# A change to a kernel

A Trainium2 kernel in Tile. Each change is traced through the code before it is run; then its result is given, and at the end why.

## The inputs

From the reference program:

~~~python
kernel_name = 'mk_conv_seq_d2_conv_nchw128_9ff37a'
~~~

The reference program's inputs, by name, type and shape:

~~~text
x: float32 [16, 128, 56, 56]
L0_conv_pos_w: float32 [128, 1, 3, 3]
L0_conv_pos_b: float32 [128]
L0_conv_ln1_g: float32 [128]
L0_conv_ln1_b: float32 [128]
L0_conv_qkv_w: float32 [128, 384]
L0_conv_qkv_b: float32 [384]
L0_conv_lepe_w: float32 [128, 1, 5, 5]
L0_conv_lepe_b: float32 [128]
L0_conv_wo_w: float32 [128, 128]
L0_conv_wo_b: float32 [128]
L0_conv_ln2_g: float32 [128]
L0_conv_ln2_b: float32 [128]
L0_conv_mlp_w1: float32 [128, 384]
L0_conv_mlp_b1: float32 [384]
L0_conv_mlp_w2: float32 [384, 128]
L0_conv_mlp_b2: float32 [128]
L1_conv_conv_w: float32 [128, 128, 3, 3]
L1_conv_conv_b: float32 [128]
L1_conv_gn_w: float32 [128]
L1_conv_gn_b: float32 [128]
L1_conv_in_proj_w: float32 [64, 16]
L1_conv_conv1d_w: float32 [32, 1, 4]
L1_conv_conv1d_b: float32 [32]
L1_conv_x_proj_w: float32 [33, 32]
L1_conv_dt_proj_w: float32 [32, 1]
L1_conv_dt_proj_b: float32 [32]
L1_conv_A_log: float32 [32, 16]
L1_conv_D: float32 [32]
L1_conv_out_proj_w: float32 [16, 32]
~~~

## The kernel

This version passes the check below. Lines that stand in the diff are not repeated here, as marked.

~~~python
from contextlib import ExitStack
from functools import partial
import numpy as np
import concourse.bass as bass
import concourse.tile as tile
# ... lines 6 to 11 stand in the diff
AX = mybir.AxisListType
PSUM = bass.MemoryType.PSUM
P = 128
H = W = 56
HW = H * W
WIN = 7
NW = WIN * WIN
WP = 64
BLK = 448
NBLK = HW // BLK
SEQS = 5
NSEQ = 25
HEADS = 4
HD = 32
TOPK = 4
HID = 384
SCALE = P ** -0.5
LN_EPS = 1e-6
GN_EPS = 1e-5
EXP_LN = "natural_log_exp_and_others"
_PERM = np.concatenate([np.arange(0, P, 2), np.arange(1, P, 2)])
def _vectors(cols):
    return np.ascontiguousarray(np.stack(cols, axis=1))
def _layer0_arrays(w):
    c = np.ascontiguousarray
    head = np.arange(P) // HD
    qkv = w["qkv_w"][_PERM].reshape(P, 3, P)
    qkv_b = w["qkv_b"].reshape(3, P)
    cols = np.zeros((P, 4, P), np.float32)
    bias = np.zeros((4, P), np.float32)
    for s in range(2):
        own = head % 2 == s
        cols[:, s, own] = qkv[:, 0, own]
        bias[s, own] = qkv_b[0, own]
    cols[:, 2:] = qkv[:, 1:]
    bias[2:] = qkv_b[1:]
    vec = [w["pos_b"][_PERM], w["ln1_g"][_PERM], w["ln1_b"][_PERM], w["lepe_b"], w["wo_b"][_PERM]]
    vec += [w["ln2_g"][_PERM], w["ln2_b"][_PERM], w["mlp_b2"][_PERM], *bias, *w["mlp_b1"].reshape(3, P)]
    return {
        "a_pos": c(w["pos_w"][_PERM].reshape(P, 9)),
        "a_lepe": c(w["lepe_w"].reshape(P, 25)),
        "a_qkv": cols,
        "a_wo": c(w["wo_w"][:, _PERM]),
        "a_w1": c(w["mlp_w1"][_PERM].reshape(P, 3, P)),
        "a_w2": c(w["mlp_w2"][:, _PERM].reshape(3, P, P).transpose(1, 0, 2)),
        "a_vec": _vectors(vec),
    }
def _layer0_constants():
    mean = np.full((P, P), 1.0 / P, np.float32)
    return {"k_ident": np.eye(P, dtype=np.float32), "k_mean": mean, "k_centre": np.eye(P, dtype=np.float32) - mean}
def _layer1_arrays(w):
    cw = w["conv_w"][_PERM][:, _PERM]
    conv = cw.transpose(1, 2, 3, 0).reshape(P, 9, P)
    inp = w["in_proj_w"]
    kern = w["conv1d_w"][:, 0, :]
    wx = np.zeros((8, 16, 8, 32), np.float32)
    kx = np.zeros((8, 16, 8, 32), np.float32)
    wz = np.zeros((8, 16, 8, 32), np.float32)
    for l in range(8):
        wz[l, :, l, :] = inp[32:].T
        for k in range(4):
            src = l - 3 + k
            if src >= 0:
                wx[src, :, l, :] = inp[:32].T
                kx[src, :, l, :] = kern[:, k][None, :]
    xp = w["x_proj_w"]
    wp = np.zeros((4, 32, 2, 4, 32), np.float32)
    wo = np.zeros((4, 32, 4, 16), np.float32)
    for l in range(4):
# ... lines 81 to 88 stand in the diff
        "b_wx": wx.reshape(P, 256),
        "b_kx": kx.reshape(P, 256),
        "b_wz": wz.reshape(P, 256),
        "b_wp": wp.reshape(P, 256),
        "b_wo": wo.reshape(P, 64),
        "b_vec": _vectors(vec),
        "b_row": c(np.broadcast_to(row, (P, row.size))),
    }
# ... lines 97 to 103 stand in the diff
    return t
def _act_set(tc, name):
    tc.keep_in_program_order(tc.nc.scalar.preload_act_table_set(name))
@with_exitstack
def layer0(ctx: ExitStack, tc: tile.TileContext, x, t, x1):
    nc = tc.nc
    NB = x.shape[0]
    xv = x.rearrange("b (c two) h w -> b two c h w", two=2)
    cst = ctx.enter_context(tc.tile_pool(name="l0c", bufs=1))
    w1 = ctx.enter_context(tc.tile_pool(name="l0w1", bufs=1))
    w2 = ctx.enter_context(tc.tile_pool(name="l0w2", bufs=2))
    w4 = ctx.enter_context(tc.tile_pool(name="l0w4", bufs=6))
    ps_g = ctx.enter_context(tc.tile_pool(name="l0pg", bufs=3, space=PSUM))
    ps_s = ctx.enter_context(tc.tile_pool(name="l0ps", bufs=2, space=PSUM))
    ps_o = ctx.enter_context(tc.tile_pool(name="l0po", bufs=1, space=PSUM))
    pos = _load(nc, cst, t["a_pos"], "pos")
    lep = _load(nc, cst, t["a_lepe"], "lep")
    wqkv = _load(nc, cst, t["a_qkv"], "wqkv")
    wo = _load(nc, cst, t["a_wo"], "wo0")
    wm1 = _load(nc, cst, t["a_w1"], "wm1")
    wm2 = _load(nc, cst, t["a_w2"], "wm2")
    vec = _load(nc, cst, t["a_vec"], "vec0")
    ident = _load(nc, cst, t["k_ident"], "ident0")
    mean = _load(nc, cst, t["k_mean"], "mean")
    centre = _load(nc, cst, t["k_centre"], "centre")
    pos_b, ln1_g, ln1_b, lepe_b, wo_b, ln2_g, ln2_b, mlp_b2 = (vec[:, i : i + 1] for i in range(8))
    bias = cst.tile([P, 7], F32, tag="bias", name="bias")
    pb = ps_g.tile([P, 7], F32, tag="g", name="pb")
    for i in range(7):
        w, b = (wqkv[:, i, :], ln1_b) if i < 4 else (wm1[:, i - 4, :], ln2_b)
        nc.tensor.matmul(pb[:, i : i + 1], lhsT=w, rhs=b, start=True, stop=True)
    nc.vector.tensor_add(bias, pb, vec[:, 8:15])
    nc.vector.tensor_scalar_mul(bias[:, 0:2], bias[:, 0:2], SCALE)
    nc.vector.tensor_scalar_mul(wqkv, wqkv, ln1_g)
    nc.vector.tensor_scalar_mul(wm1, wm1, ln2_g)
    nc.vector.tensor_scalar_add(pos[:, 4:5], pos[:, 4:5], 1.0)
    eps = cst.tile([P, 1], F32, tag="eps0", name="eps0")
    nc.vector.memset(eps, LN_EPS)
    xpad = cst.tile([P, H + 2, W + 2], F32, tag="xpad", name="xpad")
    nc.gpsimd.memset(xpad, 0.0)
    vpad = cst.tile([P, H + 4, W + 4], F32, tag="vpad", name="vpad")
    nc.gpsimd.memset(vpad, 0.0)
    def load(b):
        for two in range(2):
            nc.sync.dma_start(xpad[64 * two : 64 * two + 64, 1 : H + 1, 1 : W + 1], xv[b, two])
    def depthwise(out, padded, i, weight, size, offset):
        out = out.rearrange("c (h w) -> c h w", w=W)
        def step(k):
            dy, dx = divmod(k, size)
            src = padded[:, 8 * i + dy : 8 * i + dy + 8, dx : dx + W]
            if k == 0:
                nc.vector.tensor_scalar(out, src, weight[:, 0:1], offset, ALU.mult, ALU.add)
            else:
                nc.vector.scalar_tensor_tensor(out, src, weight[:, k : k + 1], out, ALU.mult, ALU.add)
        return [partial(step, k) for k in range(size * size)]
    def position(b, xh):
        steps = []
        for i in range(NBLK):
            steps.append(depthwise(xh[:, i * BLK : (i + 1) * BLK], xpad, i, pos, 3, pos_b))
        return steps
    def normed(n, src, out, windows):
        pc = ps_g.tile([P, BLK], F32, tag="g", name=f"pc_{n}")
        nc.tensor.matmul(pc, lhsT=centre, rhs=src, start=True, stop=True)
        sq = w2.tile([P, BLK], F32, tag="sq", name=f"sq_{n}")
        nc.scalar.activation(sq, pc, AF.Square)
        pv = ps_g.tile([P, BLK], F32, tag="g", name=f"pvar_{n}")
        nc.tensor.matmul(pv, lhsT=mean, rhs=sq, start=True, stop=True)
        rstd = w2.tile([P, BLK], F32, tag="rstd", name=f"rstd_{n}")
        nc.scalar.activation(rstd, pv, AF.Ln, bias=eps)
        nc.scalar.activation(rstd, rstd, AF.Exp, scale=-0.5)
        if windows:
            by_row = "c (r w x) -> c w r x"
            nc.vector.tensor_mul(
                out.rearrange("c (w r x) -> c w r x", w=WIN, r=8),
                pc.rearrange(by_row, r=8, w=WIN),
                rstd.rearrange(by_row, r=8, w=WIN),
            )
        else:
            nc.vector.tensor_mul(out, pc, rstd)
    def project(b, xh, q, kv):
        for i in range(NBLK):
            n = f"{b}_{i}"
            y = w2.tile([P, BLK], F32, tag="y1", name=f"y1_{n}")
            normed(f"1_{n}", xh[:, i * BLK : (i + 1) * BLK], y, True)
            wins = slice(WIN * i, WIN * i + WIN)
            for s in range(4):
                pq = ps_g.tile([P, BLK], F32, tag="g", name=f"pq_{n}_{s}")
                nc.tensor.matmul(pq, lhsT=wqkv[:, s, :], rhs=y, start=True, stop=True)
                src = pq.rearrange("c (w p) -> c w p", p=WP)
                if s < 2:
                    nc.scalar.activation(q[:, wins, s, :], src, AF.Identity, bias=bias[:, s : s + 1], scale=SCALE)
                else:
                    nc.vector.tensor_scalar_add(kv[:, wins, s - 2, :], src, bias[:, s : s + 1])
            nc.gpsimd.tensor_copy(
                vpad[:, 8 * i + 2 : 8 * i + 10, 2 : W + 2].rearrange("c r (w x) -> c w r x", x=8),
                kv[:, wins, 1, :].rearrange("c w (r x) -> c w r x", x=8),
            )
    def route(b, q, kv):
        qs = w1.tile([P, NW], F32, tag="qs", name=f"qs_{b}")
        ks = w1.tile([P, NW], F32, tag="ks", name=f"ks_{b}")
        nc.vector.tensor_reduce(qs, q.rearrange("c w s p -> c w (s p)"), AX.X, ALU.add)
        nc.vector.tensor_reduce(ks, kv[:, :, 0, :], AX.X, ALU.add)
        pl = ps_g.tile([NW, NW], F32, tag="g", name=f"pl_{b}")
        nc.tensor.matmul(pl, lhsT=qs, rhs=ks, start=True, stop=True)
        logits = w1.tile([NW, NW], F32, tag="logits", name=f"logits_{b}")
        nc.vector.tensor_copy(logits, pl)
        top = w1.tile([NW, 8], F32, tag="top", name=f"top_{b}")
        ix = w2.tile([NW, 8], U32, tag="ix", name=f"ix_{b}")
        nc.vector.max(top, logits)
        nc.vector.max_index(ix, top, logits)
        nc.vector.tensor_scalar_min(ix, ix, NW - 1)
        return ix
    def gather(n, w, kv, ix):
        sel = w4.tile([P, 2, TOPK, WP], F32, tag="sel", name=f"sel_{n}")
        _, vs = nc.values_load_multi_w_load_instructions(
            ix[w : w + 1, 0:TOPK], engines=(mybir.EngineType.SP,), min_val=0, max_val=NW - 1,
            skip_runtime_bounds_check_because="the indices are at most 48",
        )
        for j in range(TOPK):
            nc.sync.dma_start(sel[:, :, j, :], kv[:, bass.ds(vs[j], 1), :, :].rearrange("c o s p -> c (o s) p"))
        return sel
    def scores(n, w, q, sel):
        ps = ps_s.tile([P, 2, 512], F32, tag="s", name=f"ps_{n}")
        for p in range(2):
            rows = slice(64 * p, 64 * p + 64)
            nc.tensor.matmul(
                ps[:, p, 0:256], lhsT=q[rows, w, :, :].rearrange("c s p -> c (s p)"), rhs=sel[rows, 0, :, :],
                start=True, stop=True,
            )
        pv = ps_g.tile([P, 2, P], F32, tag="g", name=f"pvt_{n}")
        for h in range(2):
            nc.tensor.transpose(pv[:, h, :], sel[:, 1, 2 * h : 2 * h + 2, :].rearrange("c j p -> c (j p)"), ident)
        v = w2.tile([P, 2, P], F32, tag="v", name=f"v_{n}")
        nc.scalar.copy(v, pv)
        st = w2.tile([P, 3, 2], F32, tag="sst", name=f"sst_{n}")
        nc.vector.tensor_reduce(st[:, 0, :], ps[:, :, 0:256], AX.X, ALU.max, negate=True)
        e = w2.tile([P, 2, 256], F32, tag="e", name=f"e_{n}")
        for p in range(2):
            nc.scalar.activation(
                e[:, p, :], ps[:, p, 0:256], AF.Exp, bias=st[:, 0, p : p + 1], accum_out=st[:, 1, p : p + 1]
            )
        nc.vector.reciprocal(st[:, 2, :], st[:, 1, :])
        diag = w2.tile([P, 2, P], F32, tag="diag", name=f"diag_{n}")
        for p in range(2):
            nc.gpsimd.tensor_scalar_mul(diag[:, p, :], ident, st[:, 2, p : p + 1])
        return e, diag, v
    def attend(n, e, diag, v, out):
        pt = ps_g.tile([P, 2, 2, P], F32, tag="g", name=f"ptt_{n}")
        for p in range(2):
            for h in range(2):
                nc.tensor.matmul(
                    pt[:, p, h, :], lhsT=e[:, p, h * P : (h + 1) * P], rhs=diag[:, p, :], start=True, stop=True
                )
        at = w2.tile([P, 2, 2, P], F32, tag="att", name=f"att_{n}")
        nc.scalar.copy(at, pt)
        for head in range(HEADS):
            p, s = divmod(head, 2)
            rows = slice(HD * head, HD * head + HD)
            for h in range(2):
                nc.tensor.matmul(
                    out[rows], lhsT=v[:, h, rows], rhs=at[:, p, h, s * WP : (s + 1) * WP],
                    start=(h == 0), stop=(h == 1),
                )
    def project_out(b, i, po, lepe, xh, y2):
        n = f"{b}_{i}"
        o = w2.tile([P, BLK], F32, tag="o", name=f"o_{n}")
        nc.vector.tensor_add(
            o.rearrange("c (r w x) -> c r w x", r=8, w=WIN),
            po.rearrange("c (w r x) -> c r w x", w=WIN, r=8),
            lepe.rearrange("c (r w x) -> c r w x", r=8, w=WIN),
        )
        pw = ps_g.tile([P, BLK], F32, tag="g", name=f"pw_{n}")
        nc.tensor.matmul(pw, lhsT=wo, rhs=o, start=True, stop=True)
        blk = slice(i * BLK, (i + 1) * BLK)
        nc.vector.scalar_tensor_tensor(xh[:, blk], pw, wo_b, xh[:, blk], ALU.add, ALU.add)
        normed(f"2_{n}", xh[:, blk], y2[:, blk], False)
    def mlp(b, xh, y2):
        for i in range(NBLK):
            n = f"{b}_{i}"
            blk = slice(i * BLK, (i + 1) * BLK)
            hid = w2.tile([P, 3, BLK], F32, tag="hid", name=f"hid_{n}")
            for s in range(3):
                ph = ps_g.tile([P, BLK], F32, tag="g", name=f"ph_{n}_{s}")
                nc.tensor.matmul(ph, lhsT=wm1[:, s, :], rhs=y2[:, blk], start=True, stop=True)
                nc.scalar.activation(hid[:, s, :], ph, AF.Gelu, bias=bias[:, 4 + s : 5 + s])
            pm = ps_g.tile([P, BLK], F32, tag="g", name=f"pmlp_{n}")
            for s in range(3):
                nc.tensor.matmul(pm, lhsT=wm2[:, s, :], rhs=hid[:, s, :], start=(s == 0), stop=(s == 2))
            r = w2.tile([P, BLK], F32, tag="r", name=f"r_{n}")
            nc.vector.scalar_tensor_tensor(r, pm, mlp_b2, xh[:, blk], ALU.add, ALU.add)
            nc.sync.dma_start(x1[b][:, blk], r)
    load(0)
    xh = w2.tile([P, HW], F32, tag="xh", name="xh_0")
    for steps in position(0, xh):
        for step in steps:
            step()
    for b in range(NB):
        _act_set(tc, EXP_LN)
        q = w1.tile([P, NW, 2, WP], F32, tag="q", name=f"q_{b}")
        kv = w1.tile([P, NW, 2, WP], F32, tag="kv", name=f"kv_{b}")
        project(b, xh, q, kv)
        ix = route(b, q, kv)
        lepes = [w1.tile([P, BLK], F32, tag="lepe", name=f"lepe_{b}_0", bufs=3)]
        for step in depthwise(lepes[0], vpad, 0, lep, 5, lepe_b):
            step()
        nxt, positions = None, None
        if b + 1 < NB:
            load(b + 1)
            nxt = w2.tile([P, HW], F32, tag="xh", name=f"xh_{b + 1}")
            positions = position(b + 1, nxt)
        y2 = w1.tile([P, HW], F32, tag="y2", name=f"y2_{b}")
        held = None
        for w in range(NW):
            i, c = divmod(w, WIN)
            if c == 0:
                fill = []
                if i + 1 < WIN:
                    lepes.append(w1.tile([P, BLK], F32, tag="lepe", name=f"lepe_{b}_{i + 1}", bufs=3))
                    fill += depthwise(lepes[i + 1], vpad, i + 1, lep, 5, lepe_b)
                if positions:
                    fill += positions[i]
                share = -(-len(fill) // WIN)
            n = f"{b}_{w}"
            now = scores(n, w, q, gather(n, w, kv, ix))
            for step in fill[c * share : (c + 1) * share]:
                step()
            if held:
                attend(*held)
                if c == 0:
                    project_out(b, i - 1, po, lepes[i - 1], xh, y2)
            if c == 0:
                po = ps_o.tile([P, BLK], F32, tag="o", name=f"po_{b}_{i}")
            held = (n, *now, po[:, c * WP : (c + 1) * WP])
        attend(*held)
# ... lines 338 to 572 stand in the diff
    dram = ctx.enter_context(tc.tile_pool(name="dram", bufs=1, space=bass.MemoryType.DRAM))
    x1 = [dram.tile([P, HW], F32, tag=f"x1_{b}", name=f"x1_{b}") for b in range(NB)]
    layer0(tc, t["x"], t, x1)
    layer1(tc, x1, t, out)
def kernel(**inputs):
    import concourse.bacc as bacc
    from concourse.bass_utils import run_bass_kernel_spmd
    x = np.ascontiguousarray(inputs["x"])
    layer = [
        {k[8:]: np.asarray(v) for k, v in inputs.items() if k.startswith(f"L{i}_conv_")} for i in range(2)
    ]
    arrays = {
        "x": x,
        **_layer0_arrays(layer[0]),
        **_layer1_arrays(layer[1]),
        **_layer0_constants(),
        **_layer1_constants(),
    }
    nc = bacc.Bacc("TRN2", target_bir_lowering=False, num_devices=1)
    t = {}
    for name, a in arrays.items():
        t[name] = nc.dram_tensor(name, a.shape, mybir.dt.from_np(a.dtype), kind="ExternalInput").ap()
    out = nc.dram_tensor("out", x.shape, F32, kind="ExternalOutput").ap()
    with tile.TileContext(nc) as tc:
        network(tc, t, out)
    r = run_bass_kernel_spmd(nc, [arrays], core_ids=[0])
    return r.results[0]["out"]
~~~

## The check

Each version is built for the chip and then run in the instruction-level simulator with its race detector on. The run must end, and the outputs must be finite and agree with the reference within bounds. A version can fail by a data race, a semaphore race, a deadlock, NaN or inf, wrong values, a read of memory that it has not written, or a refusal by the build. The simulator fills memory that was never written with NaN and refuses most reads of bytes that still belong to an earlier tile. Tile gives a tile its slot at its first write; tiles of one tag take their slots in the order in which the code first writes them, while other ready work may be reordered; a deadlock over slots is found when the kernel is built.

## Change 1, to the kernel above

~~~diff
--- before.py
+++ after.py
@@ -6,6 +6,7 @@
 from concourse import mybir
 from concourse._compat import with_exitstack
 F32 = mybir.dt.float32
+F32R = mybir.dt.float32r
 U32 = mybir.dt.uint32
 AF = mybir.ActivationFunctionType
 ALU = mybir.AluOpType
@@ -81,8 +82,9 @@
         wp[l, :, 0, l, :] = xp[0][:, None]
         wp[l, :, 1, l, :] = xp[1:].T
         wo[l, :, l, :] = w["out_proj_w"].T
-    vec = [w["conv_b"][_PERM], w["gn_w"][_PERM], w["gn_b"][_PERM], np.tile(w["conv1d_b"], 4)]
-    row = np.concatenate([np.tile(w["dt_proj_w"][:, 0], 4), w["dt_proj_b"], w["D"], w["A_log"].reshape(-1)])
+    vec = [w["conv_b"][_PERM], w["gn_w"][_PERM], w["gn_b"][_PERM]]
+    vec += [np.tile(w[k], 4) for k in ("conv1d_b", "dt_proj_b", "D")]
+    row = np.concatenate([np.tile(w["dt_proj_w"][:, 0], 4), w["A_log"].reshape(-1)])
     c = np.ascontiguousarray
     return {
         "b_conv": c(conv),
@@ -97,7 +99,10 @@
 def _layer1_constants():
     group = _PERM // 32
     gmask = (group[:, None] == group[None, :]).astype(np.float32) / 32.0
-    return {"k_ident": np.eye(P, dtype=np.float32), "k_gmask": gmask}
+    own = np.zeros((4, 32, 32, 16), np.float32)
+    for d in range(32):
+        own[:, d, d] = 1.0
+    return {"k_ident": np.eye(P, dtype=np.float32), "k_gmask": gmask, "k_own": own.reshape(P, 512)}
 def _load(nc, pool, ap, name):
     t = pool.tile(list(ap.shape), F32, tag=name, name=name)
     nc.sync.dma_start(t, ap)
@@ -338,235 +343,308 @@
         project_out(b, NBLK - 1, po, lepes[NBLK - 1], xh, y2)
         mlp(b, xh, y2)
         xh = nxt
+class ActOrder:
+    def __init__(self, tc):
+        self.tc = tc
+        self.set, self.first, self.run, self.before = None, None, [], []
+    def __call__(self, name, ins):
+        if name != self.set:
+            self.set, self.first, self.before, self.run = name, ins, self.run, []
+            for other in self.before:
+                self._after(ins, other)
+        else:
+            self._after(ins, self.first)
+        self.run.append(ins)
+        return ins
+    def _after(self, ins, other):
+        self.tc.add_manual_dep(
+            ins.ins, other.ins.name,
+            mybir.DependencyInfo(mybir.DependencyClass.NoSync, mybir.DependencyReason.DATA),
+            reason="table sets",
+        )
 @with_exitstack
 def layer1(ctx: ExitStack, tc: tile.TileContext, x1, t, out):
     nc = tc.nc
     NB = out.shape[0]
     outv = out.rearrange("b (c two) h w -> b two c (h w)", two=2)
+    order = ActOrder(tc)
+    def act(out, in_, func, table, **kw):
+        return order(table, nc.scalar.activation(out, in_, func, **kw))
     cst = ctx.enter_context(tc.tile_pool(name="l1c", bufs=1))
     w1 = ctx.enter_context(tc.tile_pool(name="l1w1", bufs=1))
     w2 = ctx.enter_context(tc.tile_pool(name="l1w2", bufs=2))
-    ps_c = ctx.enter_context(tc.tile_pool(name="l1pc", bufs=2, space=PSUM))
+    w3 = ctx.enter_context(tc.tile_pool(name="l1w3", bufs=3))
+    dram = ctx.enter_context(tc.tile_pool(name="l1d", bufs=2, space=bass.MemoryType.DRAM))
+    ps_x = ctx.enter_context(tc.tile_pool(name="l1px", bufs=2, space=PSUM))
     ps_g = ctx.enter_context(tc.tile_pool(name="l1pg", bufs=4, space=PSUM))
-    ps_y = ctx.enter_context(tc.tile_pool(name="l1py", bufs=2, space=PSUM))
     conv = _load(nc, cst, t["b_conv"], "conv")
     wx = _load(nc, cst, t["b_wx"], "wx")
-    kx = _load(nc, cst, t["b_kx"], "kx")
+    kx = _load(nc, w1, t["b_kx"], "kx")
     wz = _load(nc, cst, t["b_wz"], "wz")
     wp = _load(nc, cst, t["b_wp"], "wp")
     wo = _load(nc, cst, t["b_wo"], "wo1")
     vec = _load(nc, cst, t["b_vec"], "vec1")
-    row = _load(nc, cst, t["b_row"], "row1")
+    row = _load(nc, w1, t["b_row"], "row1")
+    own = _load(nc, w1, t["k_own"], "own")
     ident = _load(nc, cst, t["k_ident"], "ident1")
     gmask = _load(nc, cst, t["k_gmask"], "gmask")
-    conv_b, gn_w, gn_b, c1_b = (vec[:, i : i + 1] for i in range(4))
-    dt_w, dt_b, d_w, aneg = row[:, 0:P], row[:, P : P + 32], row[:, P + 32 : P + 64], row[:, P + 64 :]
+    conv_b, gn_w, gn_b, c1_b, dt_b, d_w = (vec[:, i : i + 1] for i in range(6))
     nc.vector.tensor_mul(wx, wx, kx)
-    nc.vector.tensor_mul(wp[:, 0:P], wp[:, 0:P], dt_w)
-    nc.scalar.activation(aneg, aneg, AF.Exp)
-    nc.vector.tensor_scalar_mul(aneg, aneg, -1.0)
+    nc.vector.tensor_mul(wp[:, 0:P], wp[:, 0:P], row[:, 0:P])
+    wp3 = wp.rearrange("p (k x) -> p k x", k=2)
+    full = row[:, P:]
+    act(full, full, AF.Exp, "exp")
+    nc.vector.scalar_tensor_tensor(full, full, -1.0, own, ALU.mult, ALU.mult)
+    amat = cst.tile([P, 512], F32R, tag="amat", name="amat")
+    high = w1.tile([P, 512], F32R, tag="ahigh", name="ahigh")
+    nc.vector.tensor_copy(high, full)
+    for piece in range(4):
+        rows = slice(32 * piece, 32 * piece + 32)
+        if piece % 2 == 0:
+            nc.vector.tensor_copy(amat[rows], full[rows])
+        else:
+            nc.vector.tensor_sub(amat[rows], full[rows], high[rows].bitcast(F32))
     eps = cst.tile([P, 1], F32, tag="eps1", name="eps1")
     nc.vector.memset(eps, GN_EPS)
-    pad = cst.tile([P, H + 2, W + 2], F32, tag="x1pad", name="x1pad")
-    nc.gpsimd.memset(pad, 0.0)
     def convolve(b):
-        nc.sync.dma_start(pad[:, 1 : H + 1, 1 : W + 1], x1[b].rearrange("c (h w) -> c h w", w=W))
-        y = w1.tile([P, HW], F32, tag="y", name=f"y_{b}")
+        yd = dram.tile([P, HW], F32, tag="yd", name=f"yd_{b}")
         for i in range(NBLK):
-            pc = ps_c.tile([P, BLK], F32, tag="c", name=f"pc_{b}_{i}")
-            for k in range(9):
+            n = f"{b}_{i}"
+            top, end = max(8 * i - 1, 0), min(8 * i + 9, H)
+            xb = w2.tile([P, 10, W], F32, tag="xb", name=f"xb_{n}")
+            nc.sync.dma_start(
+                xb[:, 0 : end - top], x1[b][:, top * W : end * W].rearrange("c (h w) -> c h w", w=W)
+            )
+            pc = ps_g.tile([P, BLK], F32, tag="g", name=f"pc_{n}")
+            pcv = pc.rearrange("c (h w) -> c h w", w=W)
+            taps = [4] + [k for k in range(9) if k != 4]
+            for k in taps:
                 dy, dx = divmod(k, 3)
+                r0, r1 = max(0, 1 - dy - 8 * i), min(8, H + 1 - dy - 8 * i)
+                c0, c1 = max(0, 1 - dx), min(W, W + 1 - dx)
+                y0 = 8 * i + r0 + dy - 1 - top
                 nc.tensor.matmul(
-                    pc,
+                    pcv[:, r0:r1, c0:c1],
                     lhsT=conv[:, k, :],
-                    rhs=pad[:, 8 * i + dy : 8 * i + dy + 8, dx : dx + W],
-                    start=(k == 0),
-                    stop=(k == 8),
-                )
-            at = i * BLK
-            nc.scalar.activation(y[0:64, at : at + BLK], pc[0:64], AF.Identity, bias=conv_b[0:64])
-            if i == 0:
-                nc.scalar.activation(y[64:P, HW - 64 : HW], pc[64:P, 0:64], AF.Identity, bias=conv_b[64:P])
-                nc.scalar.activation(y[64:P, 0 : BLK - 64], pc[64:P, 64:BLK], AF.Identity, bias=conv_b[64:P])
+                    rhs=xb[:, y0 : y0 + r1 - r0, c0 + dx - 1 : c1 + dx - 1],
+                    start=(k == 4),
+                    stop=(k == taps[-1]),
+                )
+            yb = w2.tile([P, BLK], F32, tag="yb", name=f"yb_{n}")
+            nc.scalar.activation(yb, pc, AF.Identity, bias=conv_b)
+            nc.sync.dma_start(yd[:, i * BLK : (i + 1) * BLK], yb)
+        return yd
+    class Unit:
+        def __init__(self, b, u):
+            self.b, self.u, self.n = b, u, f"{b}_{u}"
+            self.T, self.S = (2, P) if u < NSEQ // 2 else (1, 64)
+            self.N = self.T * self.S
+            self.at = 256 * u
+    def tokens(s, yd):
+        ysl = w2.tile([P, 256], F32, tag="ysl", name=f"ysl_{s.n}")
+        pt = ps_g.tile([P, 256], F32, tag="g", name=f"pt_{s.n}")
+        if s.T == 2:
+            nc.sync.dma_start(ysl[0:64], yd[0:64, s.at : s.at + 256])
+            nc.sync.dma_start(ysl[64:P], yd[64:P, s.at + 64 : s.at + 320])
+            for i in range(2):
+                nc.tensor.transpose(pt[:, P * i : P * i + P], ysl[:, P * i : P * i + P], ident)
+        else:
+            nc.sync.dma_start(ysl[0:64, 0:64], yd[0:64, s.at : HW])
+            nc.sync.dma_start(ysl[0:64, 64:P], yd[64:P, 0:64])
+            nc.tensor.transpose(pt[:, 0:64], ysl[0:64, 0:P], ident[0:64, 0:64])
+        seq = w2.tile([P, 256], F32, tag="seq", name=f"seq_{s.n}")
+        nc.scalar.copy(seq[:, 0 : s.N], pt[:, 0 : s.N])
+        s.xt = w3.tile([P, 2, 256], F32, tag="xt", name=f"xt_{s.n}")[:, :, 0 : s.N]
+        s.zs = w3.tile([P, 2, 256], F32, tag="zs", name=f"zs_{s.n}")[:, :, 0 : s.N]
+        for to, w in ((s.xt, wx), (s.zs, wz)):
+            px = ps_g.tile([P, 2, 256], F32, tag="g", name=f"px_{s.n}")[:, :, 0 : s.N]
+            for h in range(2):
+                nc.tensor.matmul(
+                    px[:, h], lhsT=w[:, h * P : (h + 1) * P], rhs=seq[:, 0 : s.N], start=True, stop=True
+                )
+            if w is wx:
+                act(to, px, AF.Silu, "silu", bias=c1_b)
             else:
-                nc.scalar.activation(y[64:P, at - 64 : at + BLK - 64], pc[64:P], AF.Identity, bias=conv_b[64:P])
-        return y
-    def project(b, g, y):
-        n = f"{b}_{g}"
-        xc = w2.tile([P, SEQS, 256], F32, tag="xc", name=f"xc_{n}")
-        zs = w2.tile([P, SEQS, 256], F32, tag="zs", name=f"zs_{n}")
-        bc = w2.tile([P, SEQS, 256], F32, tag="bc", name=f"bc_{n}")
-        v = w1.tile([P, SEQS, 256], F32, tag="v", name=f"v_{n}")
-        for i in range(SEQS):
-            m = f"{n}_{i}"
-            at = P * (SEQS * g + i)
-            pt = ps_g.tile([P, P], F32, tag="g", name=f"pt_{m}")
-            seq = w2.tile([P, P], F32, tag="seq", name=f"seq_{m}")
-            if at + P <= HW:
-                nc.tensor.transpose(pt, y[:, at : at + P], ident)
-                nc.vector.tensor_copy(seq, pt)
+                act(to, px, AF.Silu, "silu")
+    def steps(s):
+        def tmp(tag, dtype=F32):
+            return w1.tile([P, 2, 256], dtype, tag=tag, name=f"{tag}_{s.n}")[:, :, 0 : s.N]
+        pv = ps_g.tile([P, 2, 256], F32, tag="g", name=f"pv_{s.n}")[:, :, 0 : s.N]
+        for h in range(2):
+            nc.tensor.matmul(pv[:, h], lhsT=wp3[:, 0], rhs=s.xt[:, h], start=True, stop=True)
+        e, r, q, dt = tmp("e"), tmp("r"), tmp("q"), tmp("dt")
+        nc.scalar.activation(e, pv, AF.Abs, bias=dt_b)
+        nc.scalar.activation(r, pv, AF.Relu, bias=dt_b)
+        act(e, e, AF.Exp, "exp", scale=-1.0)
+        nc.vector.tensor_scalar(q, e, 1.0, -1.0, ALU.add, ALU.add)
+        act(dt, q, AF.Ln, "exp", bias=1.0)
+        nc.vector.tensor_sub(dt, dt, q)
+        nc.gpsimd.tensor_add(r, r, e)
+        nc.vector.tensor_add(dt, dt, r)
+        hi, lo = tmp("hi", F32R), tmp("lo", F32R)
+        nc.scalar.copy(hi, dt)
+        nc.vector.tensor_sub(lo, dt, hi.bitcast(F32))
+        s.stack = w2.tile([P, 8, 256], F32R, tag="stack", name=f"stack_{s.n}")
+        for piece in range(4):
+            src = hi if piece < 2 else lo
+            rows = slice(32 * piece, 32 * piece + 32)
+            for l4 in range(4):
+                h0 = 1 if l4 == 0 else 0
+                nc.sync.dma_start(
+                    s.stack[rows].rearrange("p (h l) n -> p h l n", h=2)[:, h0:, l4, 0 : s.N].bitcast(F32),
+                    src[32 * l4 : 32 * l4 + 32, h0:].bitcast(F32),
+                )
+        dx = tmp("dx")
+        nc.vector.tensor_mul(dx, dt, s.xt)
+        s.dbc = w2.tile([P, 8, s.T, 64], F32, tag="dbc", name=f"dbc_{s.n}")
+        for i in range(s.T):
+            pd = ps_g.tile([P, 2, 2, P], F32, tag="g", name=f"pd_{s.n}_{i}")[0 : s.S]
+            cols = slice(s.S * i, s.S * i + s.S)
+            for h in range(2):
+                nc.tensor.transpose(pd[:, 0, h], dx[:, h, cols], ident)
+                nc.tensor.matmul(pd[:, 1, h], lhsT=s.xt[:, h, cols], rhs=wp3[:, 1], start=True, stop=True)
+            nc.scalar.copy(
+                s.dbc[0 : s.S, :, i, :].rearrange("p l (k d) -> p k l d", k=2),
+                pd.rearrange("p k h (l d) -> p k (h l) d", d=32),
+            )
+    def by_state(s, ap, lo, n):
+        return ap[0 : s.S].rearrange("p l t (d s) -> p (l t) d s", s=16)
+    def column(s, l0, l1, kind):
+        v = s.dbc[0 : s.S, l0:l1].rearrange("p l t x -> p (l t) x")
+        k = (l1 - l0) * s.T
+        if kind == 0:
+            return v[:, :, 0:32].unsqueeze(3).to_broadcast([s.S, k, 32, 16])
+        return v[:, :, 16 + 16 * kind : 32 + 16 * kind].unsqueeze(2).to_broadcast([s.S, k, 32, 16])
+    def scan(s):
+        rows = slice(0, s.S)
+        s.st = []
+        for lp in range(4):
+            st = w1.tile([P, 2, s.T, 512], F32, tag="st", name=f"st_{s.n}_{lp}", bufs=8)
+            k = 2 if lp < 3 else 1
+            v = st[rows, 0:k].rearrange("p l t (d s) -> p (l t) d s", s=16)
+            nc.gpsimd.tensor_mul(v, column(s, 2 * lp, 2 * lp + k, 0), column(s, 2 * lp, 2 * lp + k, 1))
+            s.st.append(st)
+        s.ys = w2.tile([P, s.T, 8, 32], F32, tag="ys", name=f"ys_{s.n}")
+        for l in range(1, 8):
+            px = ps_x.tile([P, 2, 512], F32, tag="x", name=f"pa_{s.n}_{l}")[rows, 0 : s.T]
+            for i in range(s.T):
+                nc.tensor.matmul(
+                    px[:, i], lhsT=s.stack[:, l, s.S * i : s.S * i + s.S], rhs=amat, start=True, stop=True
+                )
+            act(px, px, AF.Exp, "exp")
+            before = s.st[(l - 1) // 2][rows, (l - 1) % 2]
+            now = s.st[l // 2][rows, l % 2]
+            if l < 7:
+                nc.vector.tensor_mul(px, px, before)
+                nc.vector.tensor_add(now, px, now)
             else:
-                for r in (0, 64):
-                    nc.tensor.matmul(
-                        pt[r : r + 64, 0:64], lhsT=y[:, at:HW], rhs=ident[:, r : r + 64], start=True, stop=True
-                    )
-                nc.vector.memset(seq[:, 64:P], 0.0)
-                nc.vector.tensor_copy(seq[:, 0:64], pt[:, 0:64])
-            px = ps_g.tile([P, 2, P], F32, tag="g", name=f"px_{m}")
+                nc.vector.tensor_mul(now, px, before)
+            if l % 2:
+                weigh(s, l // 2)
+    def weigh(s, lp):
+        l0 = 1 if lp == 0 else 0
+        v = s.st[lp][0 : s.S, l0:2].rearrange("p l t (d s) -> p (l t) d s", s=16)
+        nc.gpsimd.tensor_mul(v, v, column(s, 2 * lp + l0, 2 * lp + 2, 2))
+        nc.vector.tensor_reduce(
+            s.ys[0 : s.S, :, 2 * lp + l0 : 2 * lp + 2].rearrange("p t l d -> p l t d"),
+            s.st[lp][0 : s.S, l0:2].rearrange("p l t (d s) -> p l t d s", s=16),
+            AX.X, ALU.add,
+        )
+    def finish(s, xr):
+        ends = s.dbc[0 : s.S].rearrange("p l t x -> p l (t x)")[:, 0:8:7].rearrange("p l (t x) -> p l t x", t=s.T)
+        dot = w2.tile([P, 2, s.T, 16], F32, tag="dot", name=f"dot_{s.n}")[0 : s.S]
+        sm = w2.tile([P, 2, s.T], F32, tag="sm", name=f"sm_{s.n}")[0 : s.S]
+        yo = w2.tile([P, 2, s.T, 32], F32, tag="yo", name=f"yo_{s.n}")[0 : s.S]
+        nc.vector.tensor_mul(dot, ends[:, :, :, 32:48], ends[:, :, :, 48:64])
+        nc.vector.tensor_reduce(sm, dot, AX.X, ALU.add)
+        nc.vector.tensor_mul(yo, ends[:, :, :, 0:32], sm.unsqueeze(3).to_broadcast([s.S, 2, s.T, 32]))
+        ys = s.ys[0 : s.S]
+        nc.scalar.copy(ys[:, :, 0], yo[:, 0])
+        nc.vector.tensor_add(ys[:, :, 7], ys[:, :, 7], yo[:, 1])
+        py = ps_g.tile([P, 2, 256], F32, tag="g", name=f"py_{s.n}")[:, :, 0 : s.N]
+        for i in range(s.T):
             for h in range(2):
-                nc.tensor.matmul(px[:, h, :], lhsT=wx[:, h * P : (h + 1) * P], rhs=seq, start=True, stop=True)
-            xt = w2.tile([P, 2, P], F32, tag="xt", name=f"xt_{m}")
-            nc.scalar.activation(xt, px, AF.Silu, bias=c1_b)
-            pz = ps_g.tile([P, 512], F32, tag="g", name=f"pz_{m}")
-            nc.tensor.matmul(pz[:, 0:256], lhsT=seq, rhs=wz, start=True, stop=True)
-            for h in range(2):
-                nc.tensor.transpose(pz[:, 256 + h * P : 256 + (h + 1) * P], xt[:, h, :], ident)
-            nc.scalar.activation(zs[:, i, :], pz[:, 0:256], AF.Silu)
-            nc.scalar.copy(xc[:, i, :], pz[:, 256:512])
-            pp = ps_g.tile([P, 2, 2, P], F32, tag="g", name=f"pp_{m}")
-            for h in range(2):
-                nc.tensor.matmul(pp[:, h], lhsT=xt[:, h, :], rhs=wp, start=True, stop=True)
-            nc.vector.tensor_add(
-                v[:, i, :].rearrange("p (h l d) -> p h l d", h=2, l=4),
-                pp[:, :, 0, :].rearrange("p h (l d) -> p h l d", l=4),
-                dt_b.unsqueeze(1).unsqueeze(1).to_broadcast([P, 2, 4, 32]),
-            )
-            nc.scalar.copy(bc[:, i, :].rearrange("p (h x) -> p h x", h=2), pp[:, :, 1, :])
-        e = w1.tile([P, SEQS, 256], F32, tag="e", name=f"e_{n}")
-        dt = w2.tile([P, SEQS, 256], F32, tag="dt", name=f"dt_{n}")
-        dtx = w2.tile([P, SEQS, 256], F32, tag="dtx", name=f"dtx_{n}")
-        u = dtx
-        nc.scalar.activation(e, v, AF.Abs)
-        _act_set(tc, EXP_LN)
-        nc.scalar.activation(e, e, AF.Exp, scale=-1.0)
-        nc.scalar.activation(u, e, AF.Identity, bias=1.0)
-        nc.scalar.activation(dt, u, AF.Ln)
-        nc.vector.scalar_tensor_tensor(u, u, -1.0, e, ALU.add, ALU.subtract)
-        nc.vector.scalar_tensor_tensor(u, v, 0.0, u, ALU.max, ALU.subtract)
-        nc.gpsimd.tensor_add(dt, dt, u)
-        nc.gpsimd.tensor_mul(dtx, dt, xc)
-        return xc, zs, bc, dt, dtx
-    def decay(n, i, p):
-        dt = p[3]
-        da = w2.tile([P, 7, 512], F32, tag="da", name=f"da_{n}")
-        nc.gpsimd.tensor_mul(
-            da.rearrange("p l (d s) -> p l d s", s=16),
-            dt[:, i, 32:].rearrange("p (l d) -> p l d", d=32).unsqueeze(3).to_broadcast([P, 7, 32, 16]),
-            aneg.rearrange("p (d s) -> p d s", s=16).unsqueeze(1).to_broadcast([P, 7, 32, 16]),
-        )
-        nc.scalar.activation(da, da, AF.Exp)
-        return da
-    def scan(n, i, p, da):
-        bc, dtx = p[2], p[4]
-        st = w2.tile([P, 8, 512], F32, tag="st", name=f"st_{n}")
-        nc.vector.tensor_mul(
-            st.rearrange("p l (d s) -> p l d s", s=16),
-            dtx[:, i, :].rearrange("p (l d) -> p l d", d=32).unsqueeze(3).to_broadcast([P, 8, 32, 16]),
-            bc[:, i, :].rearrange("p (l s) -> p l s", s=32)[:, :, 0:16].unsqueeze(2).to_broadcast([P, 8, 32, 16]),
-        )
-        for l in range(1, 8):
-            nc.vector.tensor_mul(da[:, l - 1, :], da[:, l - 1, :], st[:, l - 1, :])
-            nc.vector.tensor_add(st[:, l, :], st[:, l, :], da[:, l - 1, :])
-        return st
-    def weigh(i, p, st):
-        bc = p[2]
-        st4 = st.rearrange("p l (d s) -> p l d s", s=16)
-        nc.gpsimd.tensor_mul(
-            st4, st4,
-            bc[:, i, :].rearrange("p (l s) -> p l s", s=32)[:, :, 16:32].unsqueeze(2).to_broadcast([P, 8, 32, 16]),
-        )
-    def finish(n, ti, i, p, st, xr):
-        xc, zs = p[0], p[1]
-        ys = w2.tile([P, 256], F32, tag="ys", name=f"ys_{n}")
-        dx = w2.tile([P, 256], F32, tag="dx", name=f"dx_{n}")
-        nc.gpsimd.tensor_mul(
-            dx.rearrange("p (l d) -> p l d", d=32), xc[:, i, :].rearrange("p (l d) -> p l d", d=32),
-            d_w.unsqueeze(1).to_broadcast([P, 8, 32]),
-        )
-        nc.vector.tensor_reduce(ys, st.rearrange("p l (d s) -> p (l d) s", s=16), AX.X, ALU.add)
-        nc.vector.tensor_add(ys, ys, dx)
-        nc.vector.tensor_mul(ys, ys, zs[:, i, :])
-        py = ps_y.tile([P, 2, P], F32, tag="y", name=f"py_{n}")
-        for h in range(2):
-            nc.tensor.transpose(py[:, h, :], ys[:, h * P : (h + 1) * P], ident)
-        yt = w2.tile([P, 2, P], F32, tag="yt", name=f"yt_{n}")
-        nc.scalar.copy(yt, py)
-        po = ps_y.tile([P, P], F32, tag="y", name=f"po_{n}")
-        at = P * ti
-        if at + P <= HW:
-            for h in range(2):
-                nc.tensor.matmul(po[:, 64 * h : 64 * h + 64], lhsT=yt[:, h, :], rhs=wo, start=True, stop=True)
-            nc.scalar.copy(xr[:, at : at + P], po)
+                nc.tensor.transpose(
+                    py[:, h, s.S * i : s.S * i + s.S],
+                    ys[:, i, 4 * h : 4 * h + 4].rearrange("p l d -> p (l d)"),
+                    ident[0 : s.S, 0 : s.S],
+                )
+        nc.vector.scalar_tensor_tensor(py, s.xt, d_w, py, ALU.mult, ALU.add)
+        ym = w2.tile([P, 2, 256], F32, tag="ym", name=f"ym_{s.n}")[:, :, 0 : s.N]
+        nc.vector.tensor_mul(ym, py, s.zs)
+        po = ps_g.tile([P, 256], F32, tag="g", name=f"po_{s.n}")
+        if s.T == 2:
+            for i in range(2):
+                for h in range(2):
+                    c = P * i + 64 * h
+                    nc.tensor.matmul(po[:, c : c + 64], lhsT=ym[:, h, P * i : P * i + P], rhs=wo, start=True, stop=True)
+            nc.scalar.copy(xr[:, s.at : s.at + 256], po)
         else:
             for h in range(2):
                 nc.tensor.matmul(
-                    po[64 * h : 64 * h + 64, 0:64], lhsT=yt[:, h, 0:64], rhs=wo, start=True, stop=True
-                )
-            nc.scalar.copy(xr[:, at:HW], po[:, 0:64])
+                    po[64 * h : 64 * h + 64, 0:64], lhsT=ym[:, h], rhs=wo, start=True, stop=True
+                )
+            nc.scalar.copy(xr[:, s.at : HW], po[:, 0:64])
     def normalise(b, xr):
-        res = w1.tile([P, HW], F32, tag="res", name=f"res_{b}")
-        nc.sync.dma_start(res[0:64], x1[b][0:64])
-        nc.sync.dma_start(res[64:P, 0 : HW - 64], x1[b][64:P, 64:HW])
-        nc.sync.dma_start(res[64:P, HW - 64 : HW], x1[b][64:P, 0:64])
         stats = w1.tile([P, NBLK, 6], F32, tag="stats", name=f"stats_{b}")
         for i in range(NBLK):
             nc.vector.bn_stats(stats[:, i, :], xr[:, i * BLK : (i + 1) * BLK])
         mv = w1.tile([P, 2], F32, tag="mv", name=f"mv_{b}")
         nc.vector.bn_aggr(mv, stats)
-        pm = ps_y.tile([P, 2], F32, tag="y", name=f"pm_{b}")
+        pm = ps_g.tile([P, 2], F32, tag="g", name=f"pm_{b}")
         nc.tensor.matmul(pm[:, 0:1], lhsT=gmask, rhs=mv[:, 0:1], start=True, stop=True)
         gst = w1.tile([P, 6], F32, tag="gst", name=f"gst_{b}")
         nc.vector.tensor_copy(gst[:, 0:1], pm[:, 0:1])
         nc.vector.tensor_sub(gst[:, 1:2], mv[:, 0:1], gst[:, 0:1])
         nc.vector.tensor_mul(gst[:, 1:2], gst[:, 1:2], gst[:, 1:2])
         nc.vector.tensor_add(gst[:, 1:2], gst[:, 1:2], mv[:, 1:2])
-        pv = ps_y.tile([P, 2], F32, tag="y", name=f"pv_{b}")
+        pv = ps_g.tile([P, 2], F32, tag="g", name=f"pvr_{b}")
         nc.tensor.matmul(pv[:, 0:1], lhsT=gmask, rhs=gst[:, 1:2], start=True, stop=True)
-        nc.scalar.activation(gst[:, 2:3], pv[:, 0:1], AF.Sqrt, bias=eps)
-        nc.vector.reciprocal(gst[:, 3:4], gst[:, 2:3])
+        act(gst[:, 2:3], pv[:, 0:1], AF.Ln, "exp", bias=eps)
+        act(gst[:, 3:4], gst[:, 2:3], AF.Exp, "exp", scale=-0.5)
         nc.vector.tensor_mul(gst[:, 4:5], gst[:, 3:4], gn_w)
         nc.vector.tensor_mul(gst[:, 5:6], gst[:, 0:1], gst[:, 4:5])
         nc.vector.tensor_sub(gst[:, 5:6], gn_b, gst[:, 5:6])
-        nc.scalar.activation(xr, xr, AF.Silu, bias=gst[:, 5:6], scale=gst[:, 4:5])
-        nc.gpsimd.tensor_add(xr, xr, res)
-        nc.sync.dma_start(outv[b, 0], xr[0:64])
-        nc.sync.dma_start(outv[b, 1, :, 64:HW], xr[64:P, 0 : HW - 64])
-        nc.sync.dma_start(outv[b, 1, :, 0:64], xr[64:P, HW - 64 : HW])
-    def finish_tile(work):
-        b, ti, p, st, xr = work
-        finish(f"{b}_{ti}", ti, ti % SEQS, p, st, xr)
-        if ti == NSEQ - 1:
-            normalise(b, xr)
-    tiles = [(b, ti) for b in range(NB) for ti in range(NSEQ)]
-    y = convolve(0)
-    ready = {(0, 0): project(0, 0, y)}
-    da = decay("0_0", 0, ready[0, 0])
-    last = None
-    xr = None
-    for at, (b, ti) in enumerate(tiles):
-        g, i = divmod(ti, SEQS)
-        if ti == 0:
-            xr = w2.tile([P, HW], F32, tag="xr", name=f"xr_{b}")
-        if i == 1:
-            if g + 1 < NSEQ // SEQS:
-                ready[b, g + 1] = project(b, g + 1, y)
-            elif b + 1 < NB:
-                y = convolve(b + 1)
-                ready[b + 1, 0] = project(b + 1, 0, y)
-        p = ready[b, g]
-        if last:
-            weigh(last[1] % SEQS, last[2], last[3])
-        nxt = None
-        if at + 1 < len(tiles):
-            b2, t2 = tiles[at + 1]
-            nxt = decay(f"{b2}_{t2}", t2 % SEQS, ready[b2, t2 // SEQS])
-        st = scan(f"{b}_{ti}", i, p, da)
-        if last:
-            finish_tile(last)
-        last = (b, ti, p, st, xr)
-        da = nxt
-    weigh(last[1] % SEQS, last[2], last[3])
-    finish_tile(last)
+        for i in range(NBLK):
+            blk = slice(i * BLK, (i + 1) * BLK)
+            res = w2.tile([P, BLK], F32, tag="res", name=f"res_{b}_{i}")
+            nc.sync.dma_start(res[0:64], x1[b][0:64, blk])
+            lo, hi = i * BLK + 64, min((i + 1) * BLK + 64, HW)
+            nc.sync.dma_start(res[64:P, 0 : hi - lo], x1[b][64:P, lo:hi])
+            if hi - lo < BLK:
+                nc.sync.dma_start(res[64:P, hi - lo : BLK], x1[b][64:P, 0:64])
+            act(xr[:, blk], xr[:, blk], AF.Silu, "silu", bias=gst[:, 5:6], scale=gst[:, 4:5])
+            nc.gpsimd.tensor_add(res, xr[:, blk], res)
+            nc.sync.dma_start(outv[b, 0][:, blk], res[0:64])
+            nc.sync.dma_start(outv[b, 1][:, lo:hi], res[64:P, 0 : hi - lo])
+            if hi - lo < BLK:
+                nc.sync.dma_start(outv[b, 1][:, 0:64], res[64:P, hi - lo : BLK])
+    units = [Unit(b, u) for b in range(NB) for u in range(NSEQ // 2 + 1)]
+    group = [units[i : i + 2] for i in range(0, len(units), 2)]
+    yd = {0: convolve(0)}
+    xr = {}
+    def tokens_of(g):
+        for s in g:
+            if s.b not in yd:
+                yd[s.b] = convolve(s.b)
+            tokens(s, yd[s.b])
+    tokens_of(group[0])
+    steps(group[0][0])
+    for g, pair in enumerate(group):
+        for k, s in enumerate(pair):
+            if k == 0:
+                if len(pair) > 1:
+                    steps(pair[1])
+                if g + 1 < len(group):
+                    tokens_of(group[g + 1])
+            elif g + 1 < len(group):
+                steps(group[g + 1][0])
+            if s.u == 0:
+                xr[s.b] = w2.tile([P, HW], F32, tag="xr", name=f"xr_{s.b}")
+            scan(s)
+            finish(s, xr[s.b])
+            if s.u == NSEQ // 2:
+                normalise(s.b, xr[s.b])
 @with_exitstack
 def network(ctx: ExitStack, tc: tile.TileContext, t, out):
     NB = out.shape[0]
~~~

### Trace

1. Hunks in order.
   - `F32R` is added.
   - `vec` grows to six columns (`dt_proj_b`, `D` tiled by 4), and `row` becomes 128 + 512 floats.
   - `k_own` [P, 512] is added.
   - `ActOrder` adds NoSync edges between activations of different table sets.
   - Pools: `w3` with bufs=3 (tags `xt`, `zs`), DRAM pool `l1d`, `ps_x` (2 bufs), `ps_g` (4). `ps_c` and `ps_y` go.
   - `amat` and `high` are F32R.
   - `convolve` works by block with clipped taps and stores to DRAM `yd`.
   - `Unit`, `tokens`, `steps`, `scan`, `weigh`, `finish` replace the old pipeline. Tags are `ysl`, `seq`, `e`, `r`, `q`, `dt`, `hi`, `lo`, `stack`, `dx`, `dbc`, `st` (bufs=8), `ys`, `dot`, `sm`, `yo`, `ym`.
   - `normalise` goes by block, with Ln/Exp for the reciprocal root.
   - The driver runs units in pairs.

2. PSUM space. `ps_x` holds [P, 2, 512] F32, two banks, times 2 = 4. `ps_g` tiles reach [P, 2, 2, P] or [P, 2, 256], one bank each, times 4 = 4. The total is 8, which is what the Trainium skill gives per partition. Each `px[:, i]` matmul writes 512 floats, exactly one bank. Space closes.

3. SBUF per partition. Constants are about 11,100 bytes. `w1` has 7,680 for loads and `ahigh`, 7 × 2,048 for temporaries, 8 × 8,192 for `st`, and little else: about 87,800. `w2` has `stack` 16,384, `xr` 25,088, `dbc` 8,192 and the rest, about 75,200. `w3` is 2 × 3 × 2,048 = 12,288. The sum is near 186,400, well under about 208 KiB. No refusal for space.

4. Decay operand. `own` is 1 where the partition's d equals the column's d, so `full` becomes -exp(A_log) on that diagonal. `amat` pieces are high, low, high, low; `stack` pieces are hi, hi, lo, lo. The contraction gives (hi+lo)(high+low) = dt·A. Does `stack` have an unwritten read? `h0 = 1 if l4 == 0` skips l = 0 but writes l = 4, and `scan` reads l = 1..7. For T = 1 both the writes and the reads cover columns 0:64. Closed.

5. Convolution edges. Block 0, dy = 0: r0 = 1, r1 = 8, top = 0, y0 = 0, seven rows. Block 3: top = 23, end = 33, dy = 2: r0 = 0, r1 = 8, y0 = 24+0+1-23 = 2, rows 2:10. Block 6: top = 47, end = 56, dy = 2: r1 = min(8, 57-2-48) = 7, y0 = 2, rows 2:9 of nine loaded. Tap 4 comes first with `start` and covers the full block, so later partial taps add onto its output. Closed.

6. Operands of the new arithmetic. `nc.vector.tensor_mul(px, px, before)` has one PSUM input, as does `scalar_tensor_tensor(py, s.xt, d_w, py...)`. The GpSimd multiplies use `st` and `dbc`, both SBUF. `pd` is evacuated by ScalarE. Nothing here breaks the PSUM rules. Whether the builder accepts the `bitcast(F32)` DMA writes feeding an F32R matmul is something the Trainium skill does not say; it does say that a float32r destination otherwise casts, and the bitcast avoids that.

7. State slots. Each unit takes four `st` tiles of eight slots. The next unit's four are available in parallel, and a third unit's wait on reductions earlier in code. `st[3][:, 1]` is first written at l = 7 by `nc.vector.tensor_mul(now, px, before)`, before `weigh(s, 3)`. No unwritten read.

8. Values of the recurrence. At l = 1, `now` is `st[0][:, 1]`; then `if l % 2: weigh(s, l // 2)` runs `nc.gpsimd.tensor_mul(v, v, column(...2))` in place over that same row. At l = 2, `before = s.st[(l - 1) // 2][rows, (l - 1) % 2]` is `st[0][:, 1]` again, now already multiplied by C of l = 1. Is a copy kept? None is printed. The same happens from 3 to 4 and from 5 to 6. Tile orders the read after the write, so there is no race; the state carried forward is wrong. This is a value fault for any run that completes.

9. Slots of `xt`. Name the first units A0, A1 (group 0), B0, B1 (group 1). Code order is `tokens_of(group[0])`, `steps(A0)`, then for g = 0, k = 0: `steps(A1)`, `tokens_of(group[1])`, `scan(A0)`, `finish(A0)`. First writes of `xt` are A0 → slot 0, A1 → slot 1, B0 → slot 2. B1 needs a fourth slot while bufs=3, so it waits for A0's tile. A0's last reader is in `finish`: `nc.vector.scalar_tensor_tensor(py, s.xt, d_w, py, ALU.mult, ALU.add)`. `zs` has the same shape, with last reader `tensor_mul(ym, py, s.zs)`.

10. Can `finish(A0)` be scheduled ahead of B1's Silu? By PSUM slots, yes. B1's two `px` tiles hold two of the four `g` slots, which leaves two for `py` and `po` of A0. Plain data dependencies do not block it either, since `scan(A0)` uses nothing of B1. Without further edges the reordering rescues it.

11. The further edges are in `ActOrder`. Sequence of set names: silu (A0, A1), exp (`steps` of A0 and A1), silu (B0 wx, B0 wz, B1 wx, B1 wz), exp (`scan(A0)`, l = 1). At that last switch, `self.before` takes the four silu instructions, and `for other in self.before: self._after(ins, other)` puts the l = 1 Exp of A0 after every one of them. Later Exps in the run follow `self.first`. So A0's first scan Exp must follow B1's Silu into `xt`.

12. Closing the loop. B1's `act(to, px, AF.Silu, "silu", bias=c1_b)` needs A0's `xt` slot. The slot's release needs `finish(A0)`, whose `py` is written by transposes of `ys`. `ys` needs `weigh` and the `px` products, and these need `act(px, px, AF.Exp, "exp")` of A0. That Exp must follow B1's Silu. Does some other slot free earlier? A1 and B0 are finished later still, and A0's reads in `steps` do not end its life. Is the second pair ever absent? `units` has 13 per image, so even with one image group 1 is a full pair. The cycle holds on every schedule.

13. Remaining places. `normalise` covers block 6: lo = 2752, hi = 3136, width 384, with the last 64 columns filled from `x1[b][64:P, 0:64]` and stored back to columns 0:64. Its addresses close. The tail unit u = 12 has at = 3072 and 64 columns, and its `ysl` halves are both written.

14. Weighing. Two faults stand: the in-place weighing before the carry (wrong values, steady in any run) and the cycle of B1's Silu, the `xt` slot and A0's Exp. The cycle is met first, since slots are allocated when the kernel is built and no simulation follows. Should the cycle somehow not bind, wrong values would be expected. The forecast is a deadlock over slots at build.

Verdict before the run: it deadlocks (chance of passing: 3 in 100).

### Result

The version deadlocked.

~~~text
DeadlockException: Deadlock detected!
Tile res_0_2_49159 (needed by I-49160, InstDMACopy from kernel.py::611) is waiting for a slot of tag 'res' of pool 'l1w2' (bufs=2); all of that tag's slots are held by res_0_0_49145, res_0_1_49152.
Tile xb_1_2_48667 (needed by I-48668, InstDMACopy from kernel.py::415) is waiting for a slot of tag 'xb' of pool 'l1w2' (bufs=2); all of that tag's slots are held by xb_1_0_48637, xb_1_1_48652.
Tile pa_0_0_3_47188 (needed by I-47189, InstMatmult from kernel.py::531) is waiting for a slot of tag 'x' of pool 'l1px' (bufs=2); all of that tag's slots are held by pa_0_0_1_47174, pa_0_0_2_47182.
Tile xt_0_3_47154 (needed by I-47159, InstActivation from kernel.py::372) is waiting for a slot of tag 'xt' of pool 'l1w3' (bufs=3); all of that tag's slots are held by xt_0_0_46998, xt_0_1_47016, xt_0_2_47136.
Tile zs_0_3_47155 (needed by I-47163, InstActivation from kernel.py::372) is waiting for a slot of tag 'zs' of pool 'l1w3' (bufs=3); all of that tag's slots are held by zs_0_0_46999, zs_0_1_47017, zs_0_2_47137.
Tile ysl_0_6_47725 (needed by I-47727, InstDMACopy from kernel.py::447) is waiting for a slot of tag 'ysl' of pool 'l1w2' (bufs=2); all of that tag's slots are held by ysl_0_4_47427, ysl_0_5_47445.
If the tiles on a line above must be live at the same time, raise bufs= for their tag or give some of them another tag.
  line 674, in kernel: with tile.TileContext(nc) as tc:
~~~

## Trying a fix

Steps 9, 11 and 12 found this deadlock: B1 is `xt_0_3` and `zs_0_3`, barred by units `0_0` to `0_2` at bufs=3; `pa_0_0_3` waits behind the first scan `Exp`. Four units stay live, so four slots are needed. Step 8's early weighing is mended too.

~~~diff
--- before.py
+++ after.py
@@ -374,5 +374,5 @@
     w1 = ctx.enter_context(tc.tile_pool(name="l1w1", bufs=1))
     w2 = ctx.enter_context(tc.tile_pool(name="l1w2", bufs=2))
-    w3 = ctx.enter_context(tc.tile_pool(name="l1w3", bufs=3))
+    w3 = ctx.enter_context(tc.tile_pool(name="l1w3", bufs=4))
     dram = ctx.enter_context(tc.tile_pool(name="l1d", bufs=2, space=bass.MemoryType.DRAM))
     ps_x = ctx.enter_context(tc.tile_pool(name="l1px", bufs=2, space=PSUM))
@@ -540,6 +540,6 @@
             else:
                 nc.vector.tensor_mul(now, px, before)
-            if l % 2:
-                weigh(s, l // 2)
+            if l % 2 == 0 or l == 7:
+                weigh(s, (l - 1) // 2)
     def weigh(s, lp):
         l0 = 1 if lp == 0 else 0
~~~

With four slots, a unit's `xt` and `zs` are rewritten only after code that already finishes the unit four places earlier, so program order is itself a schedule. The two tags add 4,096 bytes, to about 190,500 of roughly 212,900. Weighing now follows l = 2, 4, 6 and 7, for the first three pairs after the pair's last state has been carried forward. The remaining risk is numeric or in the F32R operands, which no simulation has reached yet. Chance of passing: 83 in 100.

The patched version passed the check.

The run confirms the pair of edits in build and simulator; the patched version was not run on a chip. It cures the fault: program order becomes a valid schedule, while every `ActOrder` edge stays. The price is 4,096 bytes per partition and a later weighing of the first three pairs. Neither hunk ran alone, so the run does not prove that the weighing edit was needed.

## Why change 1 failed

The rule comes from the code: a slot may not be needed by a run of activations if its release lies behind a later run that waits for that whole run. Before the change, `project` ran one group ahead at `i == 1`, when the group before was finished, so two buffers sufficed; `weigh` followed a whole `scan`. The second rule: scale a state in place only after the last reader that needs it unscaled.

On a chip. The build stops while the instructions are being ordered, so no program exists and nothing reaches a chip.

On a chip. The build stops while the instructions are being ordered, so no program exists and nothing reaches a chip.

The trace in hindsight. The forecast of a deadlock over slots was right, and steps 9, 11 and 12 decided it.

Step 8 named a second fault, which the deadlock hid, so its effect was not run. The code bears it out, and the patched version lacks it: the weighing of the first three pairs now stands at l = 2, 4 and 6, after the next recurrence step has read the pair's second row. The last pair is still weighed at l = 7; its second row is not carried forward, since no step follows. The doubt in step 6 about `bitcast(F32)` is settled for build and simulator by the patched version, which leaves those lines as they were.

To carry over. When a change adds ordering edges between whole runs of activations, count the tiles that must be live at once for the earlier run to end, those written before that run and not yet released included, and compare with `bufs` of each tag whose release lies behind the later run. Where a state is scaled in place, check that the next recurrence step has read it first.
